# A change to a kernel

A Trainium2 kernel in raw Bass for eight cores. Each change is traced through the code before it is run; then its result is given, and at the end why.

## The inputs

From the reference program:

~~~python
kernel_name = 'mk_seq_preln_d1_jaxref_2048_523892'
def setup_inputs(seed: int = 0):
    np.random.seed(seed)
    _w = jnp.asarray
    def _L0_attn_setup():
        import jax, jax.numpy as jnp
        import numpy as np
        DIM = 2048
        N_HEAD = 16
        HEAD_DIM = DIM // N_HEAD
        key = jax.random.key(seed)
        k1, k2, k3 = jax.random.split(key, 3)
        B, N = (8, 4096)
        x = jax.random.normal(k1, (B, N, DIM), dtype=jnp.float32)
        w_qkv = jax.random.normal(k2, (3 * DIM, DIM), dtype=jnp.float32) * DIM ** (-0.5)
        w_proj = jax.random.normal(k3, (DIM, DIM), dtype=jnp.float32) * DIM ** (-0.5)
        return {'x': x, 'w_qkv': w_qkv, 'w_proj': w_proj}
    _L0_attn_in = _L0_attn_setup()
    def _L0_ffn_setup():
        import jax, jax.numpy as jnp
        import numpy as np
        LHS_BITS = 8
        RHS_BITS = 8
        def fake_quant(x, bits, axes):
            qmax = 2.0 ** (bits - 1) - 1.0
            amax = jnp.max(jnp.abs(x), axis=axes, keepdims=True)
            scale = jnp.where(amax > 0, amax / qmax, jnp.ones_like(amax))
            q = jnp.clip(jnp.round(x / scale), -qmax, qmax) * scale
            return x + jax.lax.stop_gradient(q - x)
        key = jax.random.key(seed)
        k1, k2, k3 = jax.random.split(key, 3)
        B, S, D, F = (4, 2048, 2048, 2048)
        x = jax.random.normal(k1, (B, S, D), dtype=jnp.float32)
        kernel = jax.random.normal(k2, (D, F), dtype=jnp.float32) * (1.0 / np.sqrt(D))
        bias = jax.random.normal(k3, (F,), dtype=jnp.float32) * 0.02
        return {'x': x, 'kernel': kernel, 'bias': bias}
    _L0_ffn_in = _L0_ffn_setup()
    _d = {
        "L0_attn_x": _L0_attn_in["x"],
        "L0_attn_w_qkv": _L0_attn_in["w_qkv"],
        "L0_attn_w_proj": _L0_attn_in["w_proj"],
        "L0_ffn_kernel": _L0_ffn_in["kernel"],
        "L0_ffn_bias": _L0_ffn_in["bias"],
    }
    _x0 = _d["L0_attn_x"]
    _d["L0_attn_x"] = jax.random.normal(jax.random.fold_in(jax.random.key(seed), 1), (1, 8192, 2048), dtype=_x0.dtype)
    del _x0
    return _d
~~~

## The kernel

This version passes the check below. Parts that the changes do not touch are left out, as marked.

~~~python
import numpy as np
import ml_dtypes
import concourse.bass as bass
import concourse.mybir as mybir
from concourse.bass_utils import run_bass_kernel_spmd
BF = ml_dtypes.bfloat16
F32 = mybir.dt.float32
BF16 = mybir.dt.bfloat16
I16 = mybir.dt.int16
AF = mybir.ActivationFunctionType
ALU = mybir.AluOpType
AX = mybir.AxisListType
NL, D, H, HD, E = 1024, 2048, 16, 128, 6144
NT, NC, NE, NG = 8, 16, 48, 32
SCALE = float(HD) ** -0.5
EPS = 1e-5
GUARD = 1e-30
Q = 1.0 / 127.0
MAGIC = 12582912.0
NW = 6
HEADE = 4
TAILE = NW
PREP0, PREPN = 8, 4
VT = 6
JOBS = ([(e, 0) for e in range(HEADE)] + [(e, 1) for e in range(HEADE)]
        + [(e, h) for e in range(HEADE, NE - TAILE) for h in range(2)]
        + [(e, 0) for e in range(NE - TAILE, NE)]
        + [(e, 1) for e in range(NE - TAILE, NE)])
NJ = len(JOBS)
JIDX = {jb: j for j, jb in enumerate(JOBS)}
NQ = NJ - TAILE
P0 = TAILE
Y0 = P0 + 32
NS = Y0 + 32
YORD = ([(k, u) for u in range(4) for k in range(2)]
        + [(k, u) for k in range(2, NT) for u in range(4)])
YIDX = {ku: y for y, ku in enumerate(YORD)}
L0, LP = P0 + 5, 6
LASTF = ((0, 2), (2, 3), (3, 4))
LASTC = ((1536, 1792), (1792, 2048), (0, 512), (512, 1024), (1024, 1536))
WP_WITH = {20: (0, 0), 23: (0, 1), 26: (1, 0), 29: (1, 1), 41: (0, 2), 42: (0, 3),
           43: (1, 2), 44: (1, 3), 45: (2, 0), 46: (2, 1), 47: (2, 2)}
SLOTB = (0, 1, 5)
def _qbank(j):
    if j == 10:
        return 5
    if j >= NQ:
        return SLOTB[(j - NQ) % 3]
    return j % 5 if j < NQ - 10 else j % 3
QBANK = [_qbank(j) for j in range(NJ)]
QPREV = [max([i for i in range(j) if QBANK[i] == QBANK[j]], default=None)
         for j in range(NJ)]
def build_program():
    nc = bass.Bass("TRN2", target_bir_lowering=False)
    d_xatt = nc.dram_tensor("x_att", [NL, D], F32, kind="ExternalInput").ap()
    d_xres = nc.dram_tensor("x_res", [NL, D], F32, kind="ExternalInput").ap()
    d_wqkv = nc.dram_tensor("wqkv", [128 * NE, D], F32, kind="ExternalInput").ap()
    d_wp = nc.dram_tensor("wp", [512, 8192], F32, kind="ExternalInput").ap()
    d_wk = nc.dram_tensor("wk", [D, D], F32, kind="ExternalInput").ap()
    d_bias = nc.dram_tensor("bias", [1, D], F32, kind="ExternalInput").ap()
    d_ident = nc.dram_tensor("ident", [128, 128], BF16, kind="ExternalInput").ap()
    d_neg = nc.dram_tensor("neg", [128, 128], BF16, kind="ExternalInput").ap()
    d_out = nc.dram_tensor("out", [NL, D], F32, kind="ExternalOutput").ap()
    d_kq = nc.dram_tensor("kq_spill", [512, 8192], BF16).ap()
    d_bq = nc.dram_tensor("bq_spill", [1, D], F32).ap()
    BASE = 16640
    def A(name, shape, dt, offset):
        return nc.alloc_sbuf_tensor_at(name, shape, dt, offset=BASE + offset)
    aT = A("aT", [128, 16384], BF16, offset=0)
    qT = A("qT", [128, 16384], BF16, offset=32768)
    kT = A("kT", [128, 16384], BF16, offset=65536)
    vT = A("vT", [128, 16384], BF16, offset=98304)
    wpq = [A(f"wpq{u}", [128, 8192], BF16,
             offset=131072 + 16384 * u) for u in range(4)]
    wqb = [A(f"wqb{i}", [128, 2048], BF16, offset=180224 + 4096 * i)
           for i in range(NW)]
    Ebuf = [A(f"Ebuf{i}", [128, 512], BF16, offset=204800 + 1024 * i)
            for i in range(2)]
# ... lines 79 to 83 left out
    xbuf = [A(f"xbuf{t}", [128, 2048], F32,
              offset=(131072 + 8192 * t) if t < 6 else (65536 + 8192 * (t - 6)))
            for t in range(NT)]
    abuf = [A(f"abuf{i}", [128, 2048], BF16, offset=81920 + 4096 * i)
# ... lines 88 to 105 left out
    kq = [A(f"kq{u}", [128, 8192], BF16,
            offset=16384 if u == 0 else 131072 + 16384 * (u - 1))
          for u in range(4)]
    V8 = [A(f"V8{i}", [128, 2048], BF16, offset=4096 * i) for i in range(2)]
# ... lines 110 to 112 left out
    tt = [A(f"tt{i}", [128, 2048], F32,
            offset=180224 + 8192 * i if i < 2 else 200704) for i in range(3)]
    def cc(i, n=1):
        return cols[:, i:i + n]
    C_BN = [0, 24]
    C_BN2 = [48, 72]
    C_MV = [96 + 2 * t for t in range(8)]
    C_RS = [112 + t for t in range(8)]
    C_NB = [120 + t for t in range(8)]
    C_KA, C_KS, C_KR = 128, 129, 130
    C_NM = [164, 168]
    C_DEN = [180, 184]
    C_RD = [188, 192]
    C_MV2 = [196 + 2 * t for t in range(8)]
    C_NMU = [212 + t for t in range(8)]
    C_RS2 = [220 + t for t in range(8)]
    C_AM = [228 + t for t in range(8)]
    C_SC = [287 + t for t in range(8)]
    C_RR = [244 + t for t in range(8)]
    C_SX = [252 + t for t in range(8)]
    C_YM = [260, 262]
    C_SY = [268 + t for t in range(8)]
    C_RY = [276 + t for t in range(8)]
    C_EPS = 284
    C_NHALF = 285
    pF = [nc.alloc_psum_tensor(f"pF{i}", [128, 512], F32) for i in range(6)]
    pH = [nc.alloc_psum_tensor(f"pH{i}", [128, 1024], BF16) for i in range(2)]
    sems, cnt = {}, {}
    def S_(name):
        if name not in sems:
            sems[name] = nc.semaphore(name).__enter__()
            cnt[name] = 0
        return sems[name]
    def inc(instr, name, k=1):
        h = S_(name)
        instr.then_inc(h, k)
        cnt[name] += k
        return (name, cnt[name])
    def wt(eng, handle):
        eng.wait_ge(S_(handle[0]), handle[1])
    def xr_half(b, h):
        c0 = 8192 * h + 1024 * b
        return xr[:, c0:c0 + 1024]
    def xr_quarter(b, u):
        c0 = 8192 * (u // 2) + 1024 * b + 512 * (u % 2)
        return xr[:, c0:c0 + 512]
    def xr_cols(b, c0, c1):
        o = 8192 * (c0 // 1024) + 1024 * b + c0 % 1024
        return xr[:, o:o + c1 - c0]
    def xr_tile(b):
        return xr.rearrange("p (h b c) -> p b h c", h=2, b=8)[:, b, :, :]
    def y_int(k):
        return yI[:, 2048 * k:2048 * (k + 1)]
    def halves(tile):
        return tile.rearrange("p (h c) -> p h c", h=2)
    def qkv_dst(e, h):
        T = (qT, kT, vT)[e // 16]
        return T.rearrange("p (x i t) -> p i x t", x=512, i=16, t=2)[
            :, e % 16, 256 * h:256 * h + 256, :]
    def qkv_src(j):
        return pF[QBANK[j]][:, :].rearrange("p (x t) -> p x t", x=256, t=2)
    def at_dst(t, hb):
        n0 = 128 * (t % 4)
        return aT.rearrange("p (h c n) -> p h c n", h=2, c=NC)[
            :, t // 4, 8 * hb:8 * hb + 8, n0:n0 + 128]
    def piece_dst(t, i):
        n0 = 128 * (t % 4) + 32 * i
        return aT.rearrange("p (h c n) -> p h c n", h=2, c=NC)[:, 1, :, n0:n0 + 32]
    def piece_cols(t):
        c0 = 96 + 32 * (t - VT)
        m2 = hst[:, c0:c0 + 8].rearrange("p (i k) -> p i k", i=4)
        return c0, m2, hst[:, c0 + 8:c0 + 12], hst[:, c0 + 12:c0 + 16]
    def wait_job_evac(eng, j):
        if j % 2 == 0:
            eng.wait_ge(S_("qEvV"), j // 2 + 1)
        else:
            eng.wait_ge(S_("qEvS"), j // 2 + 1)
    with nc.Block() as blk:
        @blk.sync
        def _(sync):
# ... lines 193 to 219 left out
            def v_transpose(b):
                if b == 0:
                    sync.wait_ge(S_("qEvV"), NQ // 2)
                    sync.wait_ge(S_("qEvS"), NQ // 2)
                elif b == 4:
                    sync.wait_ge(S_("qEvV"), NJ // 2)
                    sync.wait_ge(S_("qEvS"), NJ // 2)
                if b >= 2:
                    sync.wait_ge(S_("tO"), 4 * b - 4)
                inc(sync.dma_start_transpose(
                    V8[b % 2].rearrange("p (c n) -> p c n", c=NC),
                    vT[:, 2048 * b:2048 * (b + 1)]), f"vT{b}", 16)
            def l_transpose(b):
                sync.wait_ge(S_("lQ"), 2 * b + 2)
                inc(sync.dma_start_transpose(
                    xqT[:, 2048 * b:2048 * (b + 1)].rearrange(
                        "p (c n) -> p c n", c=NC), qx[:, :]), f"lT{b}", 16)
            def kq_load(u):
                if u == 0:
                    sync.wait_ge(S_("kSp0"), 128)
                    sync.wait_ge(S_("kSp1"), 128)
                    sync.wait_ge(S_("qMM"), NJ)
                else:
                    sync.wait_ge(S_("pMM"), 28 + u)
                inc(sync.dma_start(kq[u][:, :], d_kq[128 * u:128 * (u + 1), :]),
                    f"kqL{u}", 16)
            def out_store(k):
                sync.wait_ge(S_("yR"), k + 1)
                if k == NT - 2:
                    sync.wait_ge(S_("yRg"), 1)
                inc(sync.dma_start(
                    d_out[128 * k:128 * (k + 1), :].rearrange(
                        "p (h c) -> p h c", h=2), xr_tile(k)), "oS", 16)
# ... lines 253 to 256 left out
            v_transpose(5)
            v_transpose(6)
            l_transpose(1)
            v_transpose(7)
            l_transpose(2)
            sync.wait_ge(S_("tO"), NG)
            sync.wait_ge(S_("bSt"), 16)
            inc(sync.dma_start(bqb[:, :], d_bq.partition_broadcast(128)),
                "bqL", 16)
            kq_load(1)
            l_transpose(3)
            kq_load(2)
            kq_load(3)
            l_transpose(4)
            out_store(0)
            l_transpose(5)
            out_store(1)
            l_transpose(6)
            out_store(2)
            out_store(3)
            l_transpose(7)
            for k in range(4, NT - 1):
                out_store(k)
            k = NT - 1
            for i, (c0, c1) in enumerate(LASTC):
                sync.wait_ge(S_("yRq"), i + 1)
                inc(sync.dma_start(
                    d_out[128 * k:128 * (k + 1), c0:c1],
                    xr_cols(k, c0, c1)), "oS", 16)
            sync.wait_ge(S_("oS"), 16 * (NT + 4))
        @blk.gpsimd
        def _(g):
            def wq_load(e):
                inc(g.dma_start(wqb[e % NW][:, :],
                                d_wqkv[128 * e:128 * (e + 1), :]),
                    f"wL{e % NW}", 16)
            def wp_load(u, i):
                inc(g.dma_start(wpq[u][:, 2048 * i:2048 * (i + 1)],
                                d_wp[128 * u:128 * (u + 1),
                                     2048 * i:2048 * (i + 1)]),
                    f"wpL{u}", 16)
            def rstd(t):
                g.wait_ge(S_("aVar"), t + 1)
                h = inc(g.tensor_tensor(cc(C_RS[t]), cc(C_MV[t] + 1), cc(C_NHALF),
                                        ALU.pow), "aRs")
                if t < 4:
                    wt(g, h)
                    g.wait_ge(S_("aMu"), t + 1)
                    inc(g.tensor_tensor(cc(C_NB[t]), cc(C_NB[t]), cc(C_RS[t]),
                                        ALU.mult), "aRs")
            def rstd4(t):
                g.wait_ge(S_("aVar"), t + 1)
                _, m2, rs, nb = piece_cols(t)
                h = inc(g.tensor_tensor(rs, m2[:, :, 1],
                                        cc(C_NHALF).broadcast_to([128, 4]),
                                        ALU.pow), "aRs4")
                wt(g, h)
                inc(g.tensor_tensor(nb, m2[:, :, 0], rs, ALU.mult), "aRs4")
            g.wait_ge(S_("vNh"), 1)
            rstd(0)
            for e in range(NE):
                if e < 5:
                    g.wait_ge(S_(f"xL{e + 1}"), 16)
                if e >= NW:
                    g.wait_ge(S_("qMM"), JIDX[(e - NW, 1)] + 1)
                wq_load(e)
                if e < 5:
                    rstd(e + 1)
                if e == 5:
                    rstd4(6)
                    rstd4(7)
                if e == 41:
                    g.wait_ge(S_("kSp0"), 128)
                    g.wait_ge(S_("kSp1"), 128)
                if e in WP_WITH:
                    wp_load(*WP_WITH[e])
            def norm(n):
                g.wait_ge(S_("vRc"), n + 1)
                e3 = Ebuf[n % 2].rearrange("p (j n) -> p j n", j=4)
                rb = cc(C_RD[n % 2], 4).unsqueeze(2).broadcast_to([128, 4, 128])
                inc(g.tensor_tensor(e3, e3, rb, ALU.mult), "gNm")
            wp_load(2, 3)
            for n in range(NG):
                norm(n)
                if n < 4:
                    g.wait_ge(S_("qMM"), JIDX[(NE - TAILE + n, 1)] + 1)
                    wp_load(3, n)
            k = NT - 2
            g.wait_ge(S_("yZ"), k + 1)
            h1 = xr_half(k, 1)
            h = inc(g.tensor_scalar(tt[k % 3][:, 1024:2048], y_int(k)[:, 1024:2048],
                                    cc(C_SY[k]), None, ALU.mult), "gS")
            wt(g, h)
            inc(g.tensor_tensor(h1, h1, tt[k % 3][:, 1024:2048], ALU.add), "yRg")
        @blk.scalar
        def _(s):
            def norm(t):
                s.wait_ge(S_("aRs"), 2 * t + 2)
                inc(s.activation(abuf[t % 4][:, :], xbuf[t][:, :], AF.Identity,
                                 bias=cc(C_NB[t]), scale=cc(C_RS[t])), "aN")
            def norm4(t):
                s.wait_ge(S_("aRs4"), 2 * (t - VT) + 2)
                s.wait_ge(S_("aT"), 2 * (t - 3))
                _, _, rs, nb = piece_cols(t)
                for i in range(4):
                    cs = slice(512 * i, 512 * (i + 1))
                    inc(s.activation(abuf[t % 4][:, cs], xbuf[t][:, cs], AF.Identity,
                                     bias=nb[:, i:i + 1], scale=rs[:, i:i + 1]), "aN4")
            def at_evac(t):
                s.wait_ge(S_("aT"), 2 * t + 2)
                src = pH[1][:, :].rearrange("p (c n) -> p c n", c=8)
                inc(s.copy(at_dst(t, 1), src), "aEvS")
            def q_evac(j):
                e, h = JOBS[j]
                s.wait_ge(S_("qMM"), j + 1)
                if e == 16:
                    s.wait_ge(S_("bSt"), 16)
                if e < 16:
                    inc(s.activation(qkv_dst(e, h), qkv_src(j), AF.Copy,
                                     scale=SCALE), "qEvS" if j % 2 else "qEvV")
                else:
                    inc(s.copy(qkv_dst(e, h), qkv_src(j)), "qEvS")
            def k_round(ft):
                s.wait_ge(S_("kSc"), ft + 1)
                if ft >= 1:
                    s.wait_ge(S_("kQ"), ft)
                inc(s.activation(wkz.rearrange("p (c n) -> p c n", c=NC),
                                 wkf[ft % 2].rearrange("p (n c) -> p c n", c=NC),
                                 AF.Copy, bias=MAGIC), "kZ")
            def exps(g):
                s.wait_ge(S_("vMx"), g + 1)
                if g >= 2:
                    s.wait_ge(S_("vTr"), g - 1)
                for j in range(4):
                    cs = slice(128 * j, 128 * (j + 1))
                    i = s.activation(Ebuf[g % 2][:, cs], pF[3 + g % 2][:, cs],
                                     AF.Exp, bias=cc(C_NM[g % 2] + j),
                                     accum_out=cc(C_DEN[g % 2] + j))
                inc(i, "sEx")
            def mask(g):
                if g == 0:
                    s.wait_ge(S_("cN"), 16)
                    s.wait_ge(S_("qEvV"), (NQ - 10) // 2)
                if g >= 2:
                    s.wait_ge(S_("sEx"), g - 1)
                inc(s.copy(pF[3 + g % 2].rearrange("p (j n) -> p j n", j=4),
                           neg[:, :].unsqueeze(1).broadcast_to([128, 4, 128])), "sMk")
            def xres_load(b):
                s.wait_ge(S_("tS"), 4 * b + 4)
                s.wait_ge(S_(f"vT{b}"), 16)
                inc(s.dma_start(
                    xr_tile(b), d_xres[128 * b:128 * (b + 1), :].rearrange(
                        "p (h c) -> p h c", h=2)), f"xrL{b}", 16)
            def st_evac(g):
                s.wait_ge(S_("tO"), g + 1)
                inc(s.copy(sT[:, 512 * g:512 * (g + 1)], pF[2][:, :]), "sSt")
            def l_center(b, h):
                cs = slice(1024 * h, 1024 * (h + 1))
                if h == 0:
                    s.wait_ge(S_("lMu"), b + 1)
                    if b >= 1:
                        s.wait_ge(S_("lQ"), 2 * b)
                inc(s.activation(zb[:, cs], xr_half(b, h), AF.Identity,
                                 bias=cc(C_NMU[b])), "lC")
            def l_rstd(b):
                h = inc(s.activation(cc(C_RS2[b]), cc(C_MV2[b] + 1), AF.Ln,
                                     bias=cc(C_EPS)), "sS")
                wt(s, h)
                inc(s.activation(cc(C_RS2[b]), cc(C_RS2[b]), AF.Exp,
                                 scale=-0.5), "lRs")
            def l_round(b, h):
                cs = slice(1024 * h, 1024 * (h + 1))
                if h == 0:
                    s.wait_ge(S_("lR"), b + 1)
                inc(s.activation(zb[:, cs], zb[:, cs], AF.Copy,
                                 bias=MAGIC, scale=cc(C_RR[b])), "lZ")
            def y_round(k):
                s.wait_ge(S_("yS"), k + 1)
                inc(s.activation(y_int(k), tt[k % 3][:, :], AF.Relu,
                                 scale=cc(C_RY[k])), "yZ")
            s.wait_ge(S_("aVar0"), 1)
            inc(s.activation(cc(C_EPS + 2), cc(C_EPS), AF.Ln), "sS")
            norm(0)
            norm(1)
            at_evac(0)
            norm(2)
            at_evac(1)
            norm(3)
            at_evac(3)
            at_evac(4)
            q_evac(1)
            at_evac(5)
            q_evac(2)
            norm4(6)
            q_evac(3)
            norm4(7)
            for j in range(4, NQ):
                if j % 2 == 1:
                    q_evac(j)
                ft, ph = (j - PREP0) // PREPN, (j - PREP0) % PREPN
                if ph == 3 and 0 <= ft < NC:
                    k_round(ft)
                if j in (NQ - 5, NQ - 3):
                    mask((j - NQ + 5) // 2)
            for sl in range(NS + 2):
                if 1 <= sl <= TAILE and (NQ + sl - 1) % 2 == 1:
                    q_evac(NQ + sl - 1)
                b, r = (sl - L0) // LP, (sl - L0) % LP
                if 0 <= b < NT:
                    if r < 2:
                        l_center(b, r)
                    if 3 <= r < 5:
                        l_round(b, r - 3)
                if sl < NG:
                    exps(sl)
                if 2 <= sl < NG + 2:
                    st_evac(sl - 2)
                if sl < NG and sl % 4 == 3:
                    xres_load(sl // 4)
                if sl + 2 < NG:
                    mask(sl + 2)
                if 0 <= b < NT and r == 0:
                    l_rstd(b)
                r = sl - Y0 - 5
                if r in (3, 4):
                    y_round(r - 3)
                if r >= 8 and r % 4 == 0 and r // 4 < NT - 1:
                    y_round(r // 4)
            k = NT - 1
            s.wait_ge(S_("yS"), NT)
            for c0, c1 in LASTC[1:]:
                cs = slice(c0, c1)
                inc(s.activation(y_int(k)[:, cs], tt[k % 3][:, cs], AF.Relu,
                                 scale=cc(C_RY[k])), "yQ")
        @blk.vector
        def _(v):
            def stats(t):
                v.wait_ge(S_(f"xL{t}"), 16)
                c0 = C_BN[t % 2]
                for q4 in range(4):
                    h = inc(v.bn_stats(cc(c0 + 6 * q4, 6),
                                       xbuf[t][:, 512 * q4:512 * (q4 + 1)]),
                            "vS")
                wt(v, h)
                h = inc(v.bn_aggr(cc(C_MV[t], 2), cc(c0, 24)), "vS")
                wt(v, h)
                inc(v.tensor_scalar(cc(C_MV[t] + 1), cc(C_MV[t] + 1), EPS, None,
                                    ALU.add), "aVar")
                if t < 4:
                    inc(v.tensor_scalar(cc(C_NB[t]), cc(C_MV[t]), -1.0, None,
                                        ALU.mult), "aMu")
            def norm(t):
                v.wait_ge(S_("aRs"), t + 5)
                v.wait_ge(S_("aT"), 2 * (t - 3))
                inc(v.tensor_scalar(abuf[t % 4][:, :], xbuf[t][:, :], cc(C_MV[t]),
                                    cc(C_RS[t]), ALU.subtract, ALU.mult), "aN")
            def stats4(t):
                v.wait_ge(S_(f"xL{t}"), 16)
                c0 = C_BN[t % 2]
                for i in range(4):
                    h = inc(v.bn_stats(cc(c0 + 6 * i, 6),
                                       xbuf[t][:, 512 * i:512 * (i + 1)]),
                            "vS")
                wt(v, h)
                bn = hst[0:32, 0:96].rearrange("p (i q k) -> p i q k", i=4, q=4)
                for q in range(4):
                    h = inc(v.tensor_copy(
                        bn[:, :, q, :],
                        cols[32 * q:32 * q + 32, c0:c0 + 24].rearrange(
                            "p (i k) -> p i k", i=4)), "vS")
                wt(v, h)
                m0, m2, _, _ = piece_cols(t)
                for i in range(4):
                    h = inc(v.bn_aggr(hst[0:32, m0 + 2 * i:m0 + 2 * i + 2],
                                      hst[0:32, 24 * i:24 * (i + 1)]), "vS")
                wt(v, h)
                h0 = inc(v.tensor_scalar(m2[0:32, :, 0], m2[0:32, :, 0], -1.0, None,
                                         ALU.mult), "vS")
                h1 = inc(v.tensor_scalar(m2[0:32, :, 1], m2[0:32, :, 1], EPS, None,
                                         ALU.add), "vS")
                wt(v, h0)
                wt(v, h1)
                for q in range(1, 4):
                    i = v.tensor_copy(hst[32 * q:32 * q + 32, m0:m0 + 8],
                                      hst[0:32, m0:m0 + 8])
                inc(i, "aVar")
            def x_transp(t):
                for i in range(4):
                    v.wait_ge(S_("aN4"), 4 * (t - VT) + i + 1)
                    inc(v.transpose(piece_dst(t, i),
                                    abuf[t % 4][:, 512 * i:512 * (i + 1)]), "aTd")
            def at_evac(t, both=False):
                v.wait_ge(S_("aT"), 2 * t + 1)
                src = pH[0][:, :].rearrange("p (c n) -> p c n", c=8)
                inc(v.tensor_copy(at_dst(t, 0), src), "aEvV")
                if both:
                    v.wait_ge(S_("aT"), 2 * t + 2)
                    src = pH[1][:, :].rearrange("p (c n) -> p c n", c=8)
                    inc(v.tensor_copy(at_dst(t, 1), src), "aEvS")
            def q_evac(j):
                e, h = JOBS[j]
                v.wait_ge(S_("qMM"), j + 1)
                if e == 16:
                    v.wait_ge(S_("bSt"), 16)
                if e < 16:
                    inc(v.tensor_scalar(qkv_dst(e, h), qkv_src(j), SCALE, None,
                                        ALU.mult), "qEvV")
                else:
                    inc(v.tensor_copy(qkv_dst(e, h), qkv_src(j)), "qEvV")
            def scale_of(amax, sc, rc, name):
                h = inc(v.tensor_scalar(sc, amax, Q, GUARD, ALU.mult, ALU.max),
                        "vS")
                wt(v, h)
                return inc(v.reciprocal(rc, sc), name)
            def bias_quant():
                v.wait_ge(S_("bL"), 16)
                h = inc(v.reduce_max(cc(C_KA), bia[:, :], AX.X,
                                     apply_absolute_value=True), "vS")
                wt(v, h)
                h = scale_of(cc(C_KA), cc(C_KS), cc(C_KR), "vS")
# ... lines 577 to 583 left out
            def k_scale(ft):
                v.wait_ge(S_(f"kL{ft % 2}"), 16 * (ft // 2 + 1))
                w3 = wkf[ft % 2].rearrange("p (n c) -> p n c", c=NC)
                h = inc(v.reduce_max(kM[:, :], w3, AX.X,
                                     apply_absolute_value=True), "vS")
                wt(v, h)
                h = inc(v.transpose(kMT[:, :], kM[:, :]), "vS")
# ... lines 591 to 619 left out
            def k_mult(ft, h):
                wt(v, h)
                w3 = wkf[ft % 2].rearrange("p (n c) -> p n c", c=NC)
                rb = kRow[ft % 2][:, 128:256].unsqueeze(2).broadcast_to([128, 128, NC])
                inc(v.tensor_tensor(w3, w3, rb, ALU.mult), "kSc")
            def k_quant(ft):
                v.wait_ge(S_("kZ"), ft + 1)
                if ft >= 2:
                    v.wait_ge(S_(f"kSp{ft % 2}"), 16 * (ft // 2))
                inc(v.scalar_tensor_tensor(
                    kqr[ft % 2].rearrange("p (c n) -> p c n", c=NC),
                    wkz.rearrange("p (c n) -> p c n", c=NC), MAGIC,
                    kRow[ft % 2][:, 0:128].unsqueeze(1).broadcast_to([128, NC, 128]),
                    ALU.subtract, ALU.mult), "kQ")
            def row_max(g):
                v.wait_ge(S_("tS"), g + 1)
                inc(v.tensor_reduce(
                    cc(C_NM[g % 2], 4),
                    pF[3 + g % 2].rearrange("p (j n) -> p j n", j=4), AX.X,
                    ALU.max, negate=True), "vMx")
            def a_recip(g):
                v.wait_ge(S_("sEx"), g + 1)
                if g >= 2:
                    v.wait_ge(S_("gNm"), g - 1)
                inc(v.reciprocal(cc(C_RD[g % 2], 4), cc(C_DEN[g % 2], 4)),
                    "vRc")
            def a_transp(g):
                v.wait_ge(S_("gNm"), g + 1)
                if g >= 2:
                    v.wait_ge(S_("tO"), g - 1)
                inc(v.transpose(aTT[g % 2][:, :], Ebuf[g % 2][:, :]), "vTr")
            def p_evac(b, u):
                v.wait_ge(S_("pMM"), 4 * b + u + 1)
                if u == 0:
                    v.wait_ge(S_(f"xrL{b}"), 16)
                xq4 = xr_quarter(b, u)
                h = inc(v.tensor_tensor(xq4, pF[SLOTB[(P0 + 4 * b + u) % 3]][:, :], xq4,
                                        ALU.add), "pEv")
                wt(v, h)
                return inc(v.bn_stats(cc(C_BN2[b % 2] + 6 * u, 6), xq4), "vS")
            def l_mean(b, h):
                wt(v, h)
                h = inc(v.bn_aggr(cc(C_MV2[b], 2), cc(C_BN2[b % 2], 24)), "vS")
                wt(v, h)
                inc(v.tensor_scalar(cc(C_NMU[b]), cc(C_MV2[b]), -1.0, None,
                                    ALU.mult), "lMu")
            def l_max(b, h):
                cs = slice(1024 * h, 1024 * (h + 1))
                v.wait_ge(S_("lC"), 2 * b + h + 1)
                return inc(v.reduce_max(cc(C_AM[b] + 8 * h), zb[:, cs], AX.X,
                                        apply_absolute_value=True), "vS")
            def l_scale(b, h0, h1):
                wt(v, h0)
                wt(v, h1)
                h = inc(v.tensor_tensor(cc(C_AM[b]), cc(C_AM[b]),
                                        cc(C_AM[b] + 8), ALU.max), "vS")
                wt(v, h)
                scale_of(cc(C_AM[b]), cc(C_SC[b]), cc(C_RR[b]), "lR")
                v.wait_ge(S_("lRs"), b + 1)
                inc(v.tensor_tensor(cc(C_SX[b]), cc(C_SC[b]), cc(C_RS2[b]),
                                    ALU.mult), "lSx")
            def l_quant(b, h):
                cs = slice(1024 * h, 1024 * (h + 1))
                v.wait_ge(S_("lZ"), 2 * b + h + 1)
                if b >= 1 and h == 0:
                    v.wait_ge(S_(f"lT{b - 1}"), 16)
                inc(v.tensor_scalar(qx[:, cs], zb[:, cs], MAGIC, None,
                                    ALU.subtract), "lQ")
            def y_evac(k, u):
                y = YIDX[(k, u)]
                v.wait_ge(S_("yMM"), y + 1)
                if u == 0:
                    v.wait_ge(S_("lSx"), k + 1)
                if k == 0 and u == 0:
                    v.wait_ge(S_("bqL"), 16)
                cs = slice(512 * u, 512 * (u + 1))
                return inc(v.scalar_tensor_tensor(
                    tt[k % 3][:, cs], pF[y % 4][:, :], cc(C_SX[k]),
                    bqb[:, cs], ALU.mult, ALU.add), "yEv")
            def y_scale(k, h):
                wt(v, h)
                h = inc(v.reduce_max(cc(C_YM[k % 2]), tt[k % 3][:, :], AX.X),
                        "vS")
                wt(v, h)
                scale_of(cc(C_YM[k % 2]), cc(C_SY[k]), cc(C_RY[k]), "yS")
            def y_add_half(k):
                v.wait_ge(S_("yZ"), k + 1)
                h0 = xr_half(k, 0)
                inc(v.scalar_tensor_tensor(h0, y_int(k)[:, 0:1024], cc(C_SY[k]), h0,
                                           ALU.mult, ALU.add), "yR")
            def y_add(k):
                v.wait_ge(S_("yZ"), k + 1)
                inc(v.scalar_tensor_tensor(xr_tile(k), halves(y_int(k)),
                                           cc(C_SY[k]), xr_tile(k), ALU.mult,
                                           ALU.add), "yR")
            inc(v.memset(cc(C_EPS), EPS), "aVar0")
            inc(v.memset(cc(C_NHALF), -0.5), "vNh")
            inc(v.memset(aTT[0][:, :], 0.0), "vZ")
            stats(0)
            stats(1)
            at_evac(0)
            stats(2)
            at_evac(1)
            stats(3)
            at_evac(2, both=True)
            stats(4)
            at_evac(3)
            norm(4)
            q_evac(0)
            stats(5)
            at_evac(4)
            norm(5)
            at_evac(5)
            stats4(6)
            stats4(7)
            x_transp(6)
            x_transp(7)
            v.wait_ge(S_("qEvV"), 2)
            for j in range(4, NQ):
                if j % 2 == 0:
                    q_evac(j)
                ft, ph = (j - PREP0) // PREPN, (j - PREP0) % PREPN
                if ph == 0 and 0 <= ft < NC:
                    h_ks = k_scale(ft)
                if ph == 1 and 1 <= ft <= NC:
                    k_quant(ft - 1)
                if ph == 2 and 0 <= ft < NC:
                    k_mult(ft, h_ks)
                if j == PREP0 + 1:
                    bias_quant()
            for sl in range(NS + 1):
                if sl < NG:
                    row_max(sl)
                if 1 <= sl <= NG:
                    a_transp(sl - 1)
                f = sl - 1
                if 0 <= f < TAILE and (NQ + f) % 2 == 0:
                    q_evac(NQ + f)
                if P0 <= f < Y0:
                    b, u = (f - P0) // 4, (f - P0) % 4
                    h_bn = p_evac(b, u)
                    if u == 3:
                        l_mean(b, h_bn)
                if Y0 <= f < NS - 1:
                    k, u = YORD[f - Y0]
                    h_ev = y_evac(k, u)
                    if u == 3 and k < NT - 1:
                        y_scale(k, h_ev)
                    if k == NT - 1 and u >= 1:
                        if u == 1:
                            wt(v, h_ev)
# ... lines 771 to 789 left out
                if r in (3, 4):
                    y_add(r - 3)
                if r >= 8 and r % 4 == 0 and r // 4 < NT - 2:
                    y_add(r // 4)
                if sl == NS - 2:
# ... lines 795 to 806 left out
                h_ev = inc(v.scalar_tensor_tensor(
                    tt[k % 3][:, cs], pF[3 + h2][:, 0:128 * (f1 - f0)], cc(C_SX[k]),
                    bqb[:, cs], ALU.mult, ALU.add), "yEv")
                wt(v, h_ev)
                h_y2 = inc(v.reduce_max(cc(C_YM[k % 2] + 3 + h2),
                                        tt[k % 3][:, cs], AX.X), "vS")
            wt(v, h_y4)
            wt(v, h_y2)
            h = inc(v.tensor_scalar(cc(C_SY[k]), cc(C_YM[k % 2] + 5), Q,
                                    cc(C_YM[k % 2]), ALU.mult, ALU.max), "vS")
            wt(v, h)
            wt(v, inc(v.reciprocal(cc(C_RY[k]), cc(C_SY[k])), "yS"))
            for i, (c0, c1) in enumerate(LASTC):
                if i == 0:
                    h = inc(v.tensor_scalar(y_int(k)[:, c0:c1], tt[k % 3][:, c0:c1],
                                            cc(C_RY[k]), 0.0, ALU.mult, ALU.max),
                            "vS")
                    wt(v, h)
                else:
                    v.wait_ge(S_("yQ"), i)
                xp = xr_cols(k, c0, c1)
                inc(v.scalar_tensor_tensor(xp, y_int(k)[:, c0:c1], cc(C_SY[k]), xp,
                                           ALU.mult, ALU.add), "yRq")
        @blk.tensor
        def _(tn):
            def a_transpose(t):
                tn.wait_ge(S_("aN"), t + 1)
                for hb in range(2):
                    if t >= 1:
                        tn.wait_ge(S_("aEvV" if hb == 0 else "aEvS"), t)
                    for j in range(8):
                        c = 8 * hb + j
                        tr = tn.transpose(pH[hb][:, 128 * j:128 * (j + 1)],
                                          abuf[t % 4][:, 128 * c:128 * (c + 1)],
                                          ident[:, :])
                    inc(tr, "aT")
            def q_part(j, c0, c1):
                e, h = JOBS[j]
                if c0 == 0:
                    if h == 0:
                        tn.wait_ge(S_(f"wL{e % NW}"), 16 * (e // NW + 1))
                    if QPREV[j] is not None:
                        wait_job_evac(tn, QPREV[j])
                for c in range(c0, c1):
                    mm = tn.matmul(pF[QBANK[j]][:, :],
                                   wqb[e % NW][:, 128 * c:128 * (c + 1)],
                                   aT[:, 8192 * h + 512 * c:
                                      8192 * h + 512 * (c + 1)],
                                   start=(c == 0), stop=(c == NC - 1))
                if c1 == NC:
                    inc(mm, "qMM")
            def q_tiles(j, t0, t1, a=0, b=NC):
                e, h = JOBS[j]
                tn.wait_ge(S_(f"wL{e % NW}"), 16)
                if t0 == 0 and QPREV[j] is not None:
                    wait_job_evac(tn, QPREV[j])
                if 4 * h + t1 <= VT:
                    tn.wait_ge(S_("aEvV"), 4 * h + t1)
                    tn.wait_ge(S_("aEvS"), 4 * h + t1)
                else:
                    tn.wait_ge(S_("aTd"), 4 * (4 * h + t1 - VT))
                for c in range(a, b):
                    c0 = 8192 * h + 512 * c
                    mm = tn.matmul(pF[QBANK[j]][:, 128 * t0:128 * t1],
                                   wqb[e % NW][:, 128 * c:128 * (c + 1)],
                                   aT[:, c0 + 128 * t0:c0 + 128 * t1],
                                   start=(c == 0), stop=(c == NC - 1))
                if t1 == 4 and b == NC:
                    inc(mm, "qMM")
            def scores(g):
                if g == 0:
                    tn.wait_ge(S_("qEvV"), NQ // 2)
                    tn.wait_ge(S_("qEvS"), NQ // 2)
                if g == 16:
                    tn.wait_ge(S_("qEvV"), NJ // 2)
                    tn.wait_ge(S_("qEvS"), NJ // 2)
                tn.wait_ge(S_("sMk"), g + 1)
                for j in range(4):
                    out = pF[3 + g % 2][:, 128 * j:128 * (j + 1)]
                    c0 = 512 * g + 128 * j
                    mm = tn.matmul(out, qT[:, c0:c0 + 128], kT[:, c0:c0 + 128],
                                   start=False, stop=True, skip_group_check=True)
                inc(mm, "tS")
            def av(g):
                tn.wait_ge(S_("vTr"), g + 1)
                if g % 4 == 0:
                    tn.wait_ge(S_(f"vT{g // 4}"), 16)
                if g >= 1:
                    tn.wait_ge(S_("sSt"), g)
                for j in range(4):
                    cs = slice(128 * j, 128 * (j + 1))
                    c0 = 512 * (g % 4) + 128 * j
                    mm = tn.matmul(pF[2][:, cs],
                                   V8[(g // 4) % 2][:, c0:c0 + 128],
                                   aTT[g % 2][:, cs], start=True, stop=True)
                inc(mm, "tO")
            def p_part(b, u, c0, c1):
                f = P0 + 4 * b + u
                if c0 == 0:
# ... lines 906 to 909 left out
                    if f - 3 < P0:
                        wait_job_evac(tn, NQ + f - 3)
                    else:
                        tn.wait_ge(S_("pEv"), f - 3 - P0 + 1)
                for m in range(c0, c1):
                    if u == 0 and m == 12:
                        tn.wait_ge(S_("sSt"), 4 * b + 4)
                    mm = tn.matmul(pF[SLOTB[f % 3]][:, :],
# ... lines 918 to 920 left out
                                   start=(m == 0), stop=(m == NC - 1))
                if c1 == NC:
                    inc(mm, "pMM")
            def y_part(k, u, c0, c1):
                y = YIDX[(k, u)]
                if c0 == 0:
# ... lines 927 to 937 left out
                        tn.wait_ge(S_("yEv"), y - 3)
                w = kq[u].rearrange("p (f c n) -> p c f n", f=4, c=NC, n=128)
                for c in range(c0, c1):
                    mm = tn.matmul(pF[y % 4][:, :],
                                   xqT[:, 2048 * k + 128 * c:
                                       2048 * k + 128 * (c + 1)],
                                   w[:, c, :, :],
                                   start=(c == 0), stop=(c == NC - 1))
                if c1 == NC:
                    inc(mm, "yMM")
            def y_last():
                k, u = NT - 1, 3
                w = kq[u].rearrange("p (f c n) -> p c f n", f=4, c=NC, n=128)
                for h, (f0, f1) in enumerate(LASTF):
                    if h == 0:
                        tn.wait_ge(S_("yEv"), 4 * NT - 4)
                    elif h == 1:
                        tn.wait_ge(S_("sEx"), NG)
                    else:
                        tn.wait_ge(S_("pEv"), 32)
                    for c in range(NC):
                        mm = tn.matmul(pF[3 + h][:, 0:128 * (f1 - f0)],
                                       xqT[:, 2048 * k + 128 * c:
                                           2048 * k + 128 * (c + 1)],
                                       w[:, c, f0:f1, :],
                                       start=(c == 0), stop=(c == NC - 1))
                    inc(mm, "yMM")
            def warm(n):
                for i in range(n):
                    tn.matmul(pF[5][:, :], aTT[0][:, 0:128], aTT[0][:, :],
                              start=True, stop=True)
            tn.wait_ge(S_("vZ"), 1)
            warm(43)
            tn.wait_ge(S_("cL"), 16)
            for t in range(3):
                a_transpose(t)
                warm(9 if t < 2 else 7)
            q_tiles(0, 0, 3, 0, 12)
            a_transpose(3)
            q_tiles(0, 0, 3, 12, NC)
            q_tiles(0, 3, 4)
            q_part(1, 0, 8)
            a_transpose(4)
            q_part(1, 8, NC)
            q_tiles(4, 0, 1)
            q_tiles(5, 0, 1)
            q_part(2, 0, 8)
            a_transpose(5)
            q_part(2, 8, NC)
            q_tiles(6, 0, 2)
            q_tiles(4, 1, 2)
            q_tiles(5, 1, 2)
            q_part(3, 0, NC)
            q_tiles(7, 0, 2)
            q_part(8, 0, 14)
            for j in range(4, 8):
                q_tiles(j, 2, 3)
            q_part(10, 0, 14)
            for j in range(4, 8):
                q_tiles(j, 3, 4)
            q_part(8, 14, NC)
            q_part(9, 0, NC)
            q_part(10, 14, NC)
            for j in range(11, NQ):
                q_part(j, 0, NC)
            for sl in range(NS):
                if 1 <= sl < NG:
                    scores(sl)
                for half in range(2):
                    c0, c1 = 8 * half, 8 * half + 8
                    if sl == 0 and half == 1:
                        scores(0)
                    if sl < P0:
                        q_part(NQ + sl, c0, c1)
                    elif sl < Y0:
                        p_part((sl - P0) // 4, (sl - P0) % 4, c0, c1)
                    elif sl < NS - 1:
                        y_part(*YORD[sl - Y0], c0, c1)
                    elif half == 0:
                        y_last()
                    if half == 1 and 2 <= sl <= NG + 1:
                        av(sl - 2)
    return nc
_CACHE = {}
def _host_inputs(L0_attn_x, L0_attn_w_qkv, L0_attn_w_proj, L0_ffn_kernel,
                 L0_ffn_bias):
    x = np.ascontiguousarray(np.asarray(L0_attn_x, dtype=np.float32)[0])
    Wqkv = np.asarray(L0_attn_w_qkv, dtype=np.float32)
    Wqkv = np.ascontiguousarray(
# ... lines 1027 to 1063 left out
def kernel(L0_attn_x, L0_attn_w_qkv, L0_attn_w_proj, L0_ffn_kernel, L0_ffn_bias):
    in_maps, rows_all = _host_inputs(L0_attn_x, L0_attn_w_qkv, L0_attn_w_proj,
                                     L0_ffn_kernel, L0_ffn_bias)
    if "p" not in _CACHE:
        _CACHE["p"] = build_program()
    res = run_bass_kernel_spmd(_CACHE["p"], in_maps, core_ids=list(range(8)))
    out = np.empty((1, 8192, 2048), dtype=np.float32)
    for k in range(8):
        out[0, rows_all[k]] = res.results[k]["out"]
    return out
~~~

## The check

Each version is built for the chip and then run in the instruction-level simulator with its race detector on. The run must end, and the outputs must be finite and agree with the reference within bounds. A version can fail by a data race, a semaphore race, a deadlock, NaN or inf, wrong values, a read of memory that it has not written, or a refusal by the build. The simulator fills memory that was never written with NaN and refuses most reads of bytes that still belong to an earlier tile.

## Change 1, to the kernel above

~~~diff
--- before.py
+++ after.py
@@ -290,6 +290,11 @@
                 inc(g.dma_start(wqb[e % NW][:, :],
                                 d_wqkv[128 * e:128 * (e + 1), :]),
                     f"wL{e % NW}", 16)
+            def wq_half(e, i):
+                inc(g.dma_start(wqb[e][:, 1024 * i:1024 * (i + 1)],
+                                d_wqkv[128 * e:128 * (e + 1),
+                                       1024 * i:1024 * (i + 1)]),
+                    f"wL{e}" if i else f"wH{e}", 16)
             def wp_load(u, i):
                 inc(g.dma_start(wpq[u][:, 2048 * i:2048 * (i + 1)],
                                 d_wp[128 * u:128 * (u + 1),
@@ -319,7 +324,11 @@
                     g.wait_ge(S_(f"xL{e + 1}"), 16)
                 if e >= NW:
                     g.wait_ge(S_("qMM"), JIDX[(e - NW, 1)] + 1)
-                wq_load(e)
+                if e < HEADE:
+                    wq_half(e, 0)
+                    wq_half(e, 1)
+                else:
+                    wq_load(e)
                 if e < 5:
                     rstd(e + 1)
                 if e == 5:
@@ -362,7 +371,11 @@
                     cs = slice(512 * i, 512 * (i + 1))
                     inc(s.activation(abuf[t % 4][:, cs], xbuf[t][:, cs], AF.Identity,
                                      bias=nb[:, i:i + 1], scale=rs[:, i:i + 1]), "aN4")
-            def at_evac(t):
+            def at_evac(t, both=False):
+                if both:
+                    s.wait_ge(S_("aT"), 2 * t + 1)
+                    src = pH[0][:, :].rearrange("p (c n) -> p c n", c=8)
+                    inc(s.copy(at_dst(t, 0), src), "aEvV")
                 s.wait_ge(S_("aT"), 2 * t + 2)
                 src = pH[1][:, :].rearrange("p (c n) -> p c n", c=8)
                 inc(s.copy(at_dst(t, 1), src), "aEvS")
@@ -442,7 +455,7 @@
             norm(2)
             at_evac(1)
             norm(3)
-            at_evac(3)
+            at_evac(3, both=True)
             at_evac(4)
             q_evac(1)
             at_evac(5)
@@ -507,6 +520,7 @@
                                         ALU.mult), "aMu")
             def norm(t):
                 v.wait_ge(S_("aRs"), t + 5)
+                v.wait_ge(S_("aN"), t)
                 v.wait_ge(S_("aT"), 2 * (t - 3))
                 inc(v.tensor_scalar(abuf[t % 4][:, :], xbuf[t][:, :], cc(C_MV[t]),
                                     cc(C_RS[t]), ALU.subtract, ALU.mult), "aN")
@@ -723,11 +737,10 @@
             stats(3)
             at_evac(2, both=True)
             stats(4)
-            at_evac(3)
             norm(4)
             q_evac(0)
+            at_evac(4)
             stats(5)
-            at_evac(4)
             norm(5)
             at_evac(5)
             stats4(6)
@@ -840,11 +853,16 @@
                                           abuf[t % 4][:, 128 * c:128 * (c + 1)],
                                           ident[:, :])
                     inc(tr, "aT")
+            def wait_weights(e, c0, c1):
+                if e < HEADE and c0 < 8:
+                    tn.wait_ge(S_(f"wH{e}"), 16)
+                if e >= HEADE or c1 > 8:
+                    tn.wait_ge(S_(f"wL{e % NW}"), 16 * (e // NW + 1))
             def q_part(j, c0, c1):
                 e, h = JOBS[j]
+                if h == 0 and (c0 == 0 or e < HEADE):
+                    wait_weights(e, c0, c1)
                 if c0 == 0:
-                    if h == 0:
-                        tn.wait_ge(S_(f"wL{e % NW}"), 16 * (e // NW + 1))
                     if QPREV[j] is not None:
                         wait_job_evac(tn, QPREV[j])
                 for c in range(c0, c1):
@@ -857,7 +875,7 @@
                     inc(mm, "qMM")
             def q_tiles(j, t0, t1, a=0, b=NC):
                 e, h = JOBS[j]
-                tn.wait_ge(S_(f"wL{e % NW}"), 16)
+                wait_weights(e, a, b)
                 if t0 == 0 and QPREV[j] is not None:
                     wait_job_evac(tn, QPREV[j])
                 if 4 * h + t1 <= VT:
@@ -971,23 +989,25 @@
             tn.wait_ge(S_("cL"), 16)
             for t in range(3):
                 a_transpose(t)
-                warm(9 if t < 2 else 7)
-            q_tiles(0, 0, 3, 0, 12)
+                warm(9 if t < 2 else 3)
+            q_tiles(0, 0, 3, 0, 8)
             a_transpose(3)
-            q_tiles(0, 0, 3, 12, NC)
+            q_tiles(0, 0, 3, 8, NC)
             q_tiles(0, 3, 4)
             q_part(1, 0, 8)
             a_transpose(4)
             q_part(1, 8, NC)
             q_tiles(4, 0, 1)
+            q_part(2, 0, 8)
             q_tiles(5, 0, 1)
-            q_part(2, 0, 8)
             a_transpose(5)
             q_part(2, 8, NC)
-            q_tiles(6, 0, 2)
+            q_tiles(6, 0, 1)
+            q_part(3, 0, 8)
             q_tiles(4, 1, 2)
             q_tiles(5, 1, 2)
-            q_part(3, 0, NC)
+            q_tiles(6, 1, 2)
+            q_part(3, 8, NC)
             q_tiles(7, 0, 2)
             q_part(8, 0, 14)
             for j in range(4, 8):
~~~

### Trace

1. Hunks in order.
 - gpsimd `wq_half(e, i)`: half-width cast loads into `wqb[e]`; half 0 increments `wH{e}`, half 1 `wL{e}`.
 - gpsimd loop: e in 0..3 uses two halves, other e keep `wq_load`.
 - scalar `at_evac(t, both)`: ACT may also read `pH[0]` and increment `aEvV`; called for t=3.
 - vector `norm(t)`: adds a wait `aN >= t`.
 - vector order: `at_evac(3)` removed, `at_evac(4)` moved ahead of `stats(5)`.
 - tensor `wait_weights`, used in `q_part` and `q_tiles`.
 - tensor order: warm 7 to 3, job 0 split at 8 instead of 12, `q_part(2,0,8)` before `q_tiles(5,0,1)`, job 3 split at 8, `q_tiles(6,0,2)` split in two.

2. Weight semaphores. For e=0 the halves write columns 0..1023 (wH0 = 16) and 1024..2047 (wL0 = 16). Chunk c reads `wqb[e % NW][:, 128*c:128*(c+1)]`, so c 0..7 lies in half 0 and c 8..15 in half 1. `wait_weights(e, c0, c1)` waits wH when c0 < 8, and wL when c1 > 8.
 - `q_tiles(0,0,3,0,8)`: wH0 only, reads c 0..7. `q_tiles(0,0,3,8,NC)`: wL0. `q_tiles(0,3,4)`: both.
 - `q_part(1,0,8)`: wH1; `q_part(1,8,NC)`: e < 4 and h = 0, so the guard is true and wL1 >= 16 is waited. Jobs 2 and 3 likewise.
 - Job 8 (e=4, h=0): c0=0 waits wL4 >= 16; its 14..16 part waits nothing, covered by the first wait on the same queue.
 - Jobs 4..7 are (0..3, 1) through `q_tiles`, a=0, b=16: both waits.
 Each load in flight has its own semaphore, as the Trainium skill's DMA page demands. No chunk is read before its half has landed.

3. Can wL0 be met by a later load? e=6 loads `wqb[0]`, total 32, after `qMM >= JIDX[(0,1)]+1 = 5`. qMM comes in job order 0,1,2,3,4: job 3 ends at `q_part(3,8,NC)`, and 4..7 end in the (3,4) tile loop after it. The fifth count is therefore job 4, the last reader of wqb[0]; PE had waited both halves by then. wL0 holds 16 from half 1 alone until then, and e // NW + 1 = 2 gives 32 for e=6. Closed.

4. aEvV now has two writers: V for t=0,1,2,4,5, ACT for t=3. Could a wait be met by the wrong one? ACT's copy waits aT >= 7, the hb=0 increment of `a_transpose(3)`, which itself waited aEvV >= 3. So the fourth increment follows V's three. V's t=4 copy waits aT >= 9, from `a_transpose(4)` hb=0, which waits aEvV >= 4, hence after ACT's. aEvS is 0,1 ACT, 2 V, 3 onward ACT, chained the same way by hb=1. Every threshold has one possible set of increments.

5. Bank use of pH. ACT reads pH[0] for t=3 while PE writes pH[1]; each is 2 KiB per partition, a bank of its own. PE rewrites pH[0] for t=4 only after aEvV >= 4. V reading pH[0] (t=4) beside PE or ACT on pH[1] is a different bank. ACT reading PSUM and writing bf16 to `at_dst(3, 0)` in SBUF is legal, as its hb=1 copy has the same form.

6. The removed V `at_evac(3)` took its wait aT >= 7 with it, which had implied ACT's norm(3) was done before V's norm(4) incremented aN. The new line `v.wait_ge(S_("aN"), t)` gives aN >= 4 before norm(4), so PE's `aN >= 4` for `a_transpose(3)` cannot be met by V's increment. norm(5) waits 5, its own earlier one. The buffer abuf[0] is guarded by aT >= 2, abuf[1] by aT >= 4. Scale: aRs >= 9 and 10, matching 2 each for t 0..3 then 1 each.

7. Cycles. ACT: norm 0, norm 1, evac 0, norm 2, evac 1, norm 3, evac 3. norm(3) needs aRs 8, from rstd(3) after V's stats(3), and V reaches that with evac 0 and 1. V `at_evac(2)` needs `a_transpose(2)`: aN 3, aEvV 2, aEvS 2, all available. V then does stats(4), norm(4): rstd(4) sits at e=3 on gpsimd and needs aVar 5 only.
 `q_evac(0)` needs qMM 1: `q_tiles(0,3,4)` needs aEvV 4 and aEvS 4, from ACT evac 3, independent of V's later work. `at_evac(4)` needs aT 9: `q_part(1,0,8)` (wH1), then `a_transpose(4)` with aN 5 from norm(4). Then stats(5) releases rstd(5) at e=4, whose wq_load(4) is already issued; wqb[5], issued after it, is first needed by job 10. norm(5) follows, then `a_transpose(5)`. PE's work in between, `q_part(1,8,NC)`, `q_tiles(4,0,1)`, `q_part(2,0,8)`, `q_tiles(5,0,1)`, needs wL1, aEvV 5, aEvS 5, wH2 and qEvV 1, none depending on stats(5). No cycle.

8. Job banks: 0..4 for jobs 0..4, then 5→0, 6→1, 7→2, 8→3, 9→4, 10→5. `q_part(2)` is open in bank 2 while job 5 writes bank 0 and `a_transpose(5)` writes pH. `q_part(3)` is open in bank 3 while jobs 4, 5, 6 write banks 4, 0, 1. The PSUM page of the Trainium skill says a first matmul clears bits over the whole bank; no open sum shares a bank with another start. `q_tiles(6,1,2)` starts in bank 1 after the (0,1) columns had finished all 16 chunks, so their data stays.
 Previous owners: job 5 waits qEvV 1, job 6 qEvS 1 (ACT `q_evac(1)`, needing qMM 2, reached), job 7 qEvV 2 (ACT `q_evac(2)`, needing qMM 3, reached). The t0=1 piece skips the wait, but (6,0,1) on the same queue made it.

9. qEvV has V's job 0 and ACT's job 2. Could ACT's come first? It waits qMM 3, issued after `q_tiles(5,0,1)`, which waited qEvV >= 1. Ordered. V then waits qEvV >= 2 before job 4.

10. Moved aT reads: job 2's and 3's first halves read h=0 tokens, all present since `q_tiles(0,3,4)` waited 4 and 4. `q_tiles(6,0,1)` waits 5, `(6,1,2)` waits 6; columns 128:256 of h=1 belong to t=5. Closed by `tn.wait_ge(S_("aEvV"), 4 * h + t1)` and the same wait on `aEvS`.

11. stats(5) moved: it uses C_BN[1], last read by stats(3), whose `bn_aggr` is waited through `wt(v, h)`. Four new semaphores stay far below 256, the count on the core, of which some are reserved. The left-out sync lines 193..219 are not judged; wL still ends at the same totals.

12. Forecast: every changed wait closes. The riskiest new access is ACT's read of pH[0] with its aEvV increment, closed by `a_transpose` waiting aEvV >= t on both sides; next is norm(4), closed by the added aN wait. A pass is expected.

Verdict before the run: it passes the check (chance of passing: 90 in 100).

### Result

The version passed the check. It also gave the right result on a Trainium2 chip.

## Why change 1 passed

A near version failed with a semaphore race:

~~~text
SemaphoreRace: DVE (I-1169) increments semaphore 175:aN from 4 to 5 and is not ordered after PE (I-2677)'s wait for it >= 4, which can be met by Activation (I-498) (incremented it to 4) and also by this update: on hardware the wait may pass after either.
~~~

From that version to this one:

~~~diff
--- before.py
+++ after.py
@@ -521,4 +521,5 @@
             def norm(t):
                 v.wait_ge(S_("aRs"), t + 5)
+                v.wait_ge(S_("aN"), t)
                 v.wait_ge(S_("aT"), 2 * (t - 3))
                 inc(v.tensor_scalar(abuf[t % 4][:, :], xbuf[t][:, :], cc(C_MV[t]),
~~~

The weak place was the shared count `aN`. `a_transpose(3)` waits `aN >= 4`, meant for ACT's `norm(3)`. In the kernel before the change, DVE ran `at_evac(3)` before `norm(4)`. Its wait `aT >= 7` follows `a_transpose(3)`, so DVE's increment came after PE's wait.

The change gives both halves of that evacuation to ACT and drops DVE's call, and that order goes with it. What is left before `norm(4)` does not replace it: DVE's `at_evac(2, both=True)` reaches only `aT >= 6`, hence `aN` 3, and `aRs >= 9` comes from GpSimd, which does not wait for ACT's `norm(3)`.

The near version differs only by lacking `v.wait_ge(S_("aN"), t)`. Its message names DVE raising `aN` from 4 to 5 against PE's wait for >= 4, also met by Activation; by the code these are likely `norm(4)`, `a_transpose(3)` and `norm(3)`. On hardware DVE's count could be the fourth, and PE would transpose `abuf[3]` before ACT had filled it; not run.

With the line, DVE's increment comes only after the count is 4, so ACT's `norm(3)` alone can supply the fourth. The rule: a wait must not be one that can also be met by an increment ordered neither after the wait nor after the increments it counts.

The trace in hindsight. The forecast was right. Step 6 decided it: it saw that the removed `at_evac(3)` took the wait `aT >= 7` with it, and that the added `aN` wait restores the order after ACT's `norm(3)`. Step 12 placed this second, behind ACT's read of `pH[0]`; the near version's run shows the `aN` wait was a place that really breaks. Step 11's "far below 256" was never counted, and some semaphores sit in left-out lines; the passing build and chip run settle that there was room. The same runs agree with steps 7 to 10 on deadlock, banks and evacuation order.

To carry over. When a change moves work off an engine, list the order that the removed call's wait gave to that engine's later increments. Where two engines raise one count, check that each waited value can still be met only by the intended increment.
